# A change to a kernel

A Trainium2 kernel in raw Bass for eight cores. Each change is traced through the code before it is run; then its result is given, and at the end why.

## The inputs

From the reference program:

~~~python
kernel_name = 'mk_sandwich_d1_jaxref_1024_85deba'
def setup_inputs(seed: int = 0):
    np.random.seed(seed)
    _w = jnp.asarray
    def _L0_attn_setup():
        import jax, jax.numpy as jnp
        import numpy as np
        B, S, D = (4, 2048, 1024)
        KD, VD = (1024, 1024)
        key = jax.random.key(seed)
        ks = jax.random.split(key, 9)
        sc_in = 1.0 / np.sqrt(D)
        sc_v = 1.0 / np.sqrt(VD)
        return {'x': jax.random.normal(ks[0], (B, S, D), dtype=jnp.float32), 'Wq': jax.random.normal(ks[1], (KD, D), dtype=jnp.float32) * sc_in, 'bq': jax.random.normal(ks[2], (KD,), dtype=jnp.float32) * 0.01, 'Wk': jax.random.normal(ks[3], (KD, D), dtype=jnp.float32) * sc_in, 'bk': jax.random.normal(ks[4], (KD,), dtype=jnp.float32) * 0.01, 'Wv': jax.random.normal(ks[5], (VD, D), dtype=jnp.float32) * sc_in, 'bv': jax.random.normal(ks[6], (VD,), dtype=jnp.float32) * 0.01, 'Wo': jax.random.normal(ks[7], (D, VD), dtype=jnp.float32) * sc_v, 'bo': jax.random.normal(ks[8], (D,), dtype=jnp.float32) * 0.01}
    _L0_attn_in = _L0_attn_setup()
    def _L0_ffn_setup():
        import jax, jax.numpy as jnp
        import numpy as np
        INT4_QMAX = 7.0
        def simulate_quantize_int4(w):
            scale = jnp.max(jnp.abs(w)) / INT4_QMAX
            q = jnp.clip(jnp.round(w / scale), -8.0, 7.0)
            return q * scale
        key = jax.random.key(seed)
        k_x, k_w, k_bias, k_a, k_b = jax.random.split(key, 5)
        d_in, features, rank = (1024, 1024, 16)
        x = jax.random.normal(k_x, (4, 8192, d_in), dtype=jnp.float32)
        kernel = jax.random.normal(k_w, (d_in, features), dtype=jnp.float32)
        bias = jax.random.normal(k_bias, (features,), dtype=jnp.float32)
        a = jax.random.normal(k_a, (d_in, rank), dtype=jnp.float32) * (1.0 / np.sqrt(d_in))
        b = jax.random.normal(k_b, (rank, features), dtype=jnp.float32) * 0.01
        return {'x': x, 'kernel': kernel, 'bias': bias, 'a': a, 'b': b}
    _L0_ffn_in = _L0_ffn_setup()
    _d = {
        "L0_attn_x": _L0_attn_in["x"],
        "L0_attn_Wq": _L0_attn_in["Wq"],
        "L0_attn_bq": _L0_attn_in["bq"],
        "L0_attn_Wk": _L0_attn_in["Wk"],
        "L0_attn_bk": _L0_attn_in["bk"],
        "L0_attn_Wv": _L0_attn_in["Wv"],
        "L0_attn_bv": _L0_attn_in["bv"],
        "L0_attn_Wo": _L0_attn_in["Wo"],
        "L0_attn_bo": _L0_attn_in["bo"],
        "L0_ffn_kernel": _L0_ffn_in["kernel"],
        "L0_ffn_bias": _L0_ffn_in["bias"],
        "L0_ffn_a": _L0_ffn_in["a"],
        "L0_ffn_b": _L0_ffn_in["b"],
    }
    _x0 = _d["L0_attn_x"]
    _d["L0_attn_x"] = jax.random.normal(jax.random.fold_in(jax.random.key(seed), 1), (16, 4096, 1024), dtype=_x0.dtype)
    del _x0
    return _d
~~~

## The kernel

This version passes the check below. Parts that the changes do not touch are left out, as marked.

~~~python
import numpy as np
from contextlib import ExitStack
import concourse.bass as bass
import concourse.mybir as mybir
from concourse.bass_utils import run_bass_kernel_spmd
F32 = mybir.dt.float32
BF16 = mybir.dt.bfloat16
AF = mybir.ActivationFunctionType
ALU = mybir.AluOpType
AX = mybir.AxisListType
D = 1024
SEQ = 4096
NSEQ = 2
EPS = 1e-5
NEGBIG = -1.0e30
MAGIC = 12582912.0
AORD = [(1, g) for g in range(7, -1, -1)] + [(0, g) for g in range(7, -1, -1)]
NA = 4 * len(AORD)
def a_steps():
    out = [("WL", k, 1) for k in range(4)] + [("T", n) for n in range(4)]
    out += [("WL", k, 1) for k in range(4, 8)] + [("WL", k, 0) for k in range(8)] + [("BO",)]
    out += [("C", k, 1) for k in range(8)] + [("J", n) for n in range(4)] + [("C", k, 0) for k in range(8)]
# ... lines 23 to 67 left out
ASTEPS = a_steps()
JDONE = {_n: _i + 1 for _i, _n in enumerate(st[1] for st in ASTEPS if st[0] == "J")}
BORD = [(0, t) for t in (19, 31, 10, 30, 0, 29, 11, 28, 1, 27, 12, 26, 2, 25, 13, 24, 3, 23, 14, 22, 4, 21, 9, 20, 5, 18, 8, 17,
# ... lines 71 to 73 left out
FIRST = {}
# ... lines 75 to 77 left out
LAST = {_g: max(_i for _i, (_s, _t) in enumerate(BORD) if _s == 0 and _t >= 4 * _g) for _g in range(8)}
RELOAD = {}
# ... lines 80 to 82 left out
def pieces(i):
    n = BORD[i][1] + 1
    return [(0, n)] if n <= 12 else [(0, n // 2), (n // 2, n)]
NB = len(BORD)
NPC = [len(pieces(i)) for i in range(NB)]
CP = [sum(NPC[:i]) for i in range(NB + 1)]
NCH = [(t + 4) // 4 for _, t in BORD]
CS = [sum(NCH[:i]) for i in range(NB + 1)]
def slot_of(seq, g):
    return g if seq == 0 else 7 - g
def pair_ring():
    uses = [("u", 0)]
    for st in ASTEPS:
        if st[0] == "bo":
            uses.append(("bo", 0))
        elif st[0] in ("N", "V"):
            uses.append((st[0], st[1]))
    return uses
PUSE = pair_ring()
PNUM = {k: n for n, k in enumerate(PUSE)}
def build_nc():
    nc = bass.Bass("TRN2", target_bir_lowering=False, dynamic_dma_scratch_size=1024)
    x_in = nc.dram_tensor("x", [NSEQ, SEQ, D], F32, kind="ExternalInput").ap()
    w_h = {n: nc.dram_tensor(n, [D, D], F32, kind="ExternalInput").ap()
           for n in ("wq", "wk", "wv", "woT", "fk")}
    bc_h = {n: nc.dram_tensor(n, [128, 8], F32, kind="ExternalInput").ap() for n in ("bq", "bk", "bv")}
    bo_h = nc.dram_tensor("bo", [128, D], F32, kind="ExternalInput").ap()
    fbias_h = nc.dram_tensor("fbias", [1, D], F32, kind="ExternalInput").ap()
    fa_h = nc.dram_tensor("fa", [128, 128], F32, kind="ExternalInput").ap()
    fb_h = nc.dram_tensor("fb", [16, D], F32, kind="ExternalInput").ap()
    y_out = nc.dram_tensor("y", [NSEQ, SEQ, D], F32, kind="ExternalOutput").ap()
    g_scr = nc.dram_tensor("g_scr", [NSEQ, 32, 128, 1024], BF16, kind="Internal").ap()
    h_scr = nc.dram_tensor("h_scr", [8, 128, 4096], BF16, kind="Internal").ap()
    v_scr = nc.dram_tensor("v_scr", [8, 128, 4096], BF16, kind="Internal").ap()
    ident_f_h = nc.inline_tensor(np.eye(128, dtype=np.float32), "ident_f").ap()
# ... lines 118 to 121 left out
    with ExitStack() as ctx:
        ec = ctx.enter_context
        def sb(name, cols, dt, parts=128):
            return ec(nc.sbuf_tensor(name, [parts, cols], dt))
        def over(name, cols, dt):
            with nc.sbuf_tensor(name, [128, cols], dt) as t:
                pass
            return t
        with nc.sbuf_tensor("wqb", [128, 8192], BF16) as wqb, nc.sbuf_tensor("wkb", [128, 8192], BF16) as wkb:
            pass
        with nc.sbuf_tensor("wvb", [128, 8192], BF16) as wvb:
            pass
        with nc.sbuf_tensor("fbst", [128, 1024], F32) as fbst:
            pass
        hT = sb("hT", 8 * 4096, BF16)
        wst = over("wst", 16384, F32)
        V = sb("V", 8 * 4096, BF16)
        woTb = over("woTb", 8192, BF16)
        W = sb("W", 8192, BF16)
        with nc.sbuf_tensor("M", [128, 8192], BF16) as M:
            with nc.sbuf_tensor("hP", [128, 4096], BF16) as hP, nc.sbuf_tensor("bkB", [128, 1024], BF16) as bkB, \
                    nc.sbuf_tensor("bvB", [128, 1024], BF16) as bvB, nc.sbuf_tensor("bqb", [128, 8], BF16) as bqb:
                pass
            with nc.sbuf_tensor("N", [128, 8192], BF16) as N, nc.sbuf_tensor("Gst", [128, 4096], BF16) as Gst, \
                    nc.sbuf_tensor("u", [128, 1024], F32) as u, nc.sbuf_tensor("h", [128, 3072], BF16) as h:
                pass
        SA = sb("SA", 4096, F32)
        P = sb("P", 4096, BF16)
        PT = sb("PT", 2 * 4096, BF16)
        h2 = sb("h2", 2 * 1024, BF16)
        h2T = sb("h2T", 2 * 1024, BF16)
        ec(nc.sbuf_tensor("gap", [128, 1024], BF16))
        a_f = over("a_f", 128, F32)
        with nc.sbuf_tensor("junk", [128, 1024], BF16) as junk, nc.sbuf_tensor("boT", [128, 1024], F32) as boT:
            pass
        Gq = sb("Gq", 3 * 1024, BF16)
        xr = sb("xr", 4 * 1024, F32)
        mask = sb("mask", 128, F32)
        a_bf = sb("a_bf", 256, BF16)
        identf = over("identf", 128, F32)
        B4 = sb("B4", 1024, BF16)
        xaT = sb("xaT", 256, BF16)
        one16 = sb("one16", 1, F32)
        cq = sb("cq", 64, F32)
        st = sb("st", 4 * 64, F32)
        stA = sb("stA", 4 * 24, F32)
        g0 = sb("g0", 9, F32)
        fq = sb("fq", 32, F32)
        mhalf = sb("mhalf", 1, F32)
        onesf = sb("onesf", 128, F32, 1)
        bcol = sb("bcol", 24, F32)
        def ps(name, cols, dt):
            return ec(nc.psum_tensor(name, [128, cols], dt))
        S0, S1, S2, X0 = ps("S0", 512, F32), ps("S1", 512, F32), ps("S2", 512, F32), ps("X0", 512, F32)
        O = ps("O", 1024, F32)
        F = ps("F", 1024, F32)
        SR, PP = (S0, S1, S2), (O, F)
        MB = (S0[:], S1[:], S2[:], X0[:], O[:, 0:512], O[:, 512:1024], F[:, 0:512], F[:, 512:1024])
        def sem(name):
            return ec(nc.semaphore(name))
        cst_ld, fb_ld, bo_ld = sem("cst_ld"), sem("fb_ld"), sem("bo_ld")
        w_ld = [sem(f"w_ld{i}") for i in range(16)]
        bias_d, castq_d, castk_d, castv_d, casto_d, ones_d = (
            sem(n) for n in ("bias_d", "castq_d", "castk_d", "castv_d", "casto_d", "ones_d"))
        m_d, m_eva, m_evv, u_d, u_ev, gc_d, gc_ev, bo_d, bo_ev, n_d, n_ev = (
            sem(n) for n in ("m_d", "m_eva", "m_evv", "u_d", "u_ev", "gc_d", "gc_ev", "bo_d", "bo_ev", "n_d", "n_ev"))
        xa_ld = [sem(f"xa_ld{i}") for i in range(4)]
        a_bn, a_ag, a_ve, a_r, a_nb, h_d, c_d, c0_d = (
            sem(n) for n in ("a_bn", "a_ag", "a_ve", "a_r", "a_nb", "h_d", "c_d", "c0_d"))
        g_d, g_ev, v_d, v_ev = (sem(n) for n in ("g_d", "g_ev", "v_d", "v_ev"))
        gst_st = [sem(f"gst_st{i}") for i in range(4)]
        hs_st = [sem(f"hs_st{i}") for i in range(8)]
        vs_st = [sem(f"vs_st{i}") for i in range(8)]
        fm_d, fq_d, fs_d, fw_d, fz_d, fb4_d = (sem(n) for n in ("fm_d", "fq_d", "fs_d", "fw_d", "fz_d", "fb4_d"))
        gq_ld = [sem(f"gq_ld{i}") for i in range(3)]
        x_ld = [sem(f"x_ld{i}") for i in range(4)]
        y_st = [sem(f"y_st{i}") for i in range(4)]
        hl_ld = [sem(f"hl_ld{i}") for i in range(8)]
        vl_ld = [sem(f"vl_ld{i}") for i in range(8)]
        s_d, abs_d, mk_d, mx_d, mm_d, nm_d, exp_d, pv_d = (
            sem(n) for n in ("s_d", "abs_d", "mk_d", "mx_d", "mm_d", "nm_d", "exp_d", "pv_d"))
        ob_d, oa_d, oe_d, or_d, om_d, x1_d, xb_d, xg_d, r2_d, n2_d = (
            sem(n) for n in ("ob_d", "oa_d", "oe_d", "or_d", "om_d", "x1_d", "xb_d", "xg_d", "r2_d", "n2_d"))
        h2_d, xp_d, xa_ev, ff_d = (sem(n) for n in ("h2_d", "xp_d", "xa_ev", "ff_d"))
        hx_tr = [sem(f"hx_tr{i}") for i in range(4)]
        h2_tr = [sem(f"h2_tr{i}") for i in range(2)]
        pt_tr = [[sem(f"pt_tr{i}{p}") for p in range(2)] for i in range(2)]
        ol_d, ov_d, xv_d, fv_d, fb_d, fg_d, fr_d, fn_d, z_d, cf_d, y_d = (
            sem(n) for n in ("ol_d", "ov_d", "xv_d", "fv_d", "fb_d", "fg_d", "fr_d", "fn_d", "z_d", "cf_d", "y_d"))
        def pair_free(e, num):
            if num == 0:
                e.wait_ge(m_evv, 7)
                return
            if num == 1:
                e.wait_ge(m_eva, 8)
                e.wait_ge(m_evv, 8)
                return
            kind, i = PUSE[num - 2]
            if kind == "u":
# ... lines 221 to 225 left out
            else:
                e.wait_ge(v_ev, i + 1)
        def sA(n, lo, hi=None):
            b = (n % 4) * 24
            return stA[:, b + lo:b + (lo + 1 if hi is None else hi)]
        def sB(i, lo, hi=None):
            b = (i % 4) * 64
            return st[:, b + lo:b + (lo + 1 if hi is None else hi)]
        def xs(i):
            return xr[:, (i % 4) * 1024:(i % 4 + 1) * 1024]
        def hs(n):
            return hP[:, n * 1024:(n + 1) * 1024] if n < 4 else h[:, (n % 3) * 1024:(n % 3 + 1) * 1024]
        def a_slot(n):
            seq, g = AORD[n // 4]
            return g, 4 * g + n % 4
        block = ec(nc.Block())
        def tensor_prog(t):
            for k in range(8):
                t.wait_ge(castq_d, k + 1)
                t.wait_ge(castk_d, k + 1)
                for c in range(8):
                    mm = t.matmul(out=MB[c], lhsT=wqb[:, k * 1024 + c * 128:k * 1024 + (c + 1) * 128],
                                  rhs=wkb[:, k * 1024:k * 1024 + 512], start=(k == 0), stop=(k == 7))
                    if k == 7:
                        mm.then_inc(m_d, 1)
            for k in range(8):
                for c in range(8):
                    if k == 0:
                        t.wait_ge(m_evv if c % 2 else m_eva, c // 2 + 1)
                    mm = t.matmul(out=MB[c], lhsT=wqb[:, k * 1024 + c * 128:k * 1024 + (c + 1) * 128],
                                  rhs=wkb[:, k * 1024 + 512:k * 1024 + 1024], start=(k == 0), stop=(k == 7))
                    if k == 7:
                        mm.then_inc(m_d, 1)
            t.wait_ge(bias_d, 4)
            t.wait_ge(m_evv, 5)
# ... lines 261 to 264 left out
            for k in range(8):
                mm = t.matmul(out=S0[:, 8:9], lhsT=bkB[:, k * 128:(k + 1) * 128], rhs=bqb[:, k:k + 1],
                              start=(k == 0), stop=(k == 7))
            mm.then_inc(gc_d, 1)
            pair_free(t, 0)
            for hh in range(2):
                for k in range(8):
                    mm = t.matmul(out=O[:, hh * 512:(hh + 1) * 512], lhsT=bkB[:, k * 128:(k + 1) * 128],
                                  rhs=wqb[:, k * 1024 + hh * 512:k * 1024 + (hh + 1) * 512],
                                  start=(k == 0), stop=(k == 7))
            mm.then_inc(u_d, 1)
            for step in ASTEPS:
                tensor_a(t, *step)
# ... lines 278 to 286 left out
        def tensor_a(t, kind, a=0, c=0):
            if kind == "G":
# ... lines 289 to 299 left out
                if c == 0:
                    for k in range(4):
                        t.wait_ge(hx_tr[k], 16 * (a + 1))
                for dc in range(8):
                    mm = t.matmul(out=SR[n % 3][:], lhsT=M[:, dc * 1024 + c * 128:dc * 1024 + (c + 1) * 128],
                                  rhs=hT[:, g * 4096 + dc * 512:g * 4096 + (dc + 1) * 512],
                                  start=(dc == 0), stop=(dc == 7))
                mm.then_inc(g_d, 1)
            elif kind == "bo":
                num = PNUM["bo", 0]
                pair_free(t, num)
                t.wait_ge(casto_d, 8)
                for hh in range(2):
                    for k in range(8):
                        mm = t.matmul(out=PP[num % 2][:, hh * 512:(hh + 1) * 512], lhsT=bvB[:, k * 128:(k + 1) * 128],
                                      rhs=woTb[:, k * 1024 + hh * 512:k * 1024 + (hh + 1) * 512],
                                      start=(k == 0), stop=(k == 7))
                mm.then_inc(bo_d, 1)
            elif kind == "N":
                num = PNUM["N", a]
                pair_free(t, num)
                t.wait_ge(castv_d, 8)
                for k in range(8):
                    for hh in range(2):
                        mm = t.matmul(out=PP[num % 2][:, hh * 512:(hh + 1) * 512],
                                      lhsT=wvb[:, k * 1024 + a * 128:k * 1024 + (a + 1) * 128],
                                      rhs=woTb[:, k * 1024 + hh * 512:k * 1024 + (hh + 1) * 512],
                                      start=(k == 0), stop=(k == 7))
                mm.then_inc(n_d, 1)
            elif kind == "V":
                n = a
# ... lines 331 to 335 left out
                for dc in range(8):
                    for hh in range(2):
                        mm = t.matmul(out=PP[num % 2][:, hh * 512:(hh + 1) * 512],
                                      lhsT=hT[:, g * 4096 + dc * 512 + (n % 4) * 128:g * 4096 + dc * 512 + (n % 4 + 1) * 128],
                                      rhs=N[:, dc * 1024 + hh * 512:dc * 1024 + (hh + 1) * 512],
                                      start=(dc == 0), stop=(dc == 7))
                mm.then_inc(v_d, 1)
            elif kind == "Q":
                if a == 0:
                    t.wait_ge(fs_d, 1)
                    t.transpose(out=X0[0:1, 0:128], in_=fq[:, 8:9], identity=identf[:]).then_inc(fq_d, 1)
                else:
                    t.wait_ge(ones_d, 1)
# ... lines 349 to 351 left out
        def ffn_bank(i, hh):
            if i == NB - 3:
                return SR[hh][:]
            return (O if i == NB - 2 else F)[:, hh * 512:(hh + 1) * 512]
        def values_pair(i):
            return F if i == NB - 1 else O
        def pt_use(i, p):
            return sum(NPC[j] > p for j in range(i % 2, i, 2))
        def scores(t, i):
            seq, tile = BORD[i]
            t.wait_ge(gq_ld[i % 3], 16 * (i // 3 + 1))
            for c in range(NCH[i]):
# ... lines 364 to 366 left out
                if j < 3:
                    t.wait_ge(g_ev, 126 + j)
                else:
                    t.wait_ge(abs_d, j - 2)
                if seq and FIRST[seq, c] == i:
                    t.wait_ge(hl_ld[sl], 16)
                for dc in range(8):
                    mm = t.matmul(out=SR[(j + 2) % 3][:, 0:wd], lhsT=Gq[:, (i % 3) * 1024 + dc * 128:(i % 3) * 1024 + (dc + 1) * 128],
                                  rhs=hT[:, sl * 4096 + dc * 512:sl * 4096 + dc * 512 + wd],
                                  start=(dc == 0), stop=(dc == 7))
                mm.then_inc(s_d, 1)
        def values(t, i):
            seq, tile = BORD[i]
            if i == NB - 1:
                t.wait_ge(z_d, NB - 3)
            elif i:
                t.wait_ge(x1_d, i)
            else:
                t.wait_ge(v_ev, NA)
            for h0, h1 in ((0, 1), (1, 2)) if i == NB - 1 else ((0, 2),):
                for blk in range(tile + 1):
                    for p, (lo, hi) in enumerate(pieces(i)):
                        if blk == lo:
                            t.wait_ge(pt_tr[i % 2][p], 16 * (pt_use(i, p) + 1))
                    sl = slot_of(seq, blk // 4)
                    if seq and blk % 4 == 0 and FIRST[seq, blk // 4] == i:
                        t.wait_ge(vl_ld[sl], 16)
                    for hh in range(h0, h1):
                        mm = t.matmul(out=values_pair(i)[:, hh * 512:(hh + 1) * 512],
                                      lhsT=PT[:, (i % 2) * 4096 + blk * 128:(i % 2) * 4096 + (blk + 1) * 128],
                                      rhs=V[:, sl * 4096 + (blk % 4) * 1024 + hh * 512:sl * 4096 + (blk % 4) * 1024 + (hh + 1) * 512],
                                      start=(blk == 0), stop=(blk == tile))
                mm.then_inc(pv_d, 1)
        def ffn(t, i):
            o = (i % 2) * 1024
            t.wait_ge(h2_tr[i % 2], 16 * (i // 2 + 1))
            if i:
                t.wait_ge(xa_ev, i)
            for dc in range(8):
                q = 32 * (dc % 4)
                mm = t.matmul(out=X0[q:q + 32, 0:128], lhsT=a_bf[:, dc * 32:(dc + 1) * 32],
                              rhs=h2T[:, o + dc * 128:o + (dc + 1) * 128], start=(dc < 4), stop=(dc >= 4),
                              tile_position=(0, q))
            mm.then_inc(xp_d, 1)
            if i == NB - 3:
                t.wait_ge(abs_d, CS[NB])
            elif i > NB - 3:
                t.wait_ge(x1_d, i + 1)
            elif i:
                t.wait_ge(z_d, i)
            else:
                t.wait_ge(v_ev, NA)
                t.wait_ge(fw_d, 8)
                t.wait_ge(fb4_d, 1)
            for h0, h1 in ((0, 1), (1, 2)) if i == NB - 1 else ((0, 2),):
                for dc in range(8):
                    for hh in range(h0, h1):
                        t.matmul(out=ffn_bank(i, hh), lhsT=h2T[:, o + dc * 128:o + (dc + 1) * 128],
                                 rhs=W[:, dc * 1024 + hh * 512:dc * 1024 + (hh + 1) * 512], start=(dc == 0), stop=False)
                t.wait_ge(xa_ev, i + 1)
                for hh in range(h0, h1):
                    mm = t.matmul(out=ffn_bank(i, hh), lhsT=xaT[:, (i % 2) * 128:(i % 2 + 1) * 128],
                                  rhs=B4[:, hh * 512:(hh + 1) * 512], start=False, stop=True)
                mm.then_inc(ff_d, 1)
        def vector_prog(v):
            v.memset(a_bf[:], 0.0).then_inc(bias_d, 1)
# ... lines 433 to 437 left out
            for n in range(4):
                stats(v, n)
            v.wait_ge(cst_ld, 16 * 7)
            v.wait_ge(bias_d, 1)
            v.tensor_copy(out=a_bf.ap().rearrange("p (dc r) -> p dc r", r=32)[:, :, 0:16],
                          in_=a_f.ap().rearrange("p (dc r) -> p dc r", r=16)).then_inc(bias_d, 1)
            v.tensor_copy(out=bqb[:], in_=bcol[:, 0:8]).then_inc(bias_d, 1)
            for dst, c0 in ((bkB, 8), (bvB, 16)):
# ... lines 446 to 449 left out
            v.wait_ge(gc_d, 1)
            v.tensor_scalar_mul(out=g0[:], in0=S0[:, 0:9], scalar1=1.0 / 32.0).then_inc(gc_ev, 1)
            v.wait_ge(u_d, 1)
            v.tensor_scalar_mul(out=u[:], in0=O[:], scalar1=1.0 / 32.0).then_inc(u_ev, 1)
            for step in ASTEPS:
                vector_a(v, *step)
            for i in range(-1, NB):
                first = i + 1 >= NB or BORD[i + 1][1] < 2
                early = first or NCH[i + 1] <= 3
                here = i >= 2 and i < NB - 1
                if 0 <= i - 1:
                    attn_stats(v, i - 1)
                    if first and here:
                        xa_evac(v, i - 2)
                    attn_out(v, i - 1)
                    if early and not first and here:
                        xa_evac(v, i - 2)
                    attn_out2(v, i - 1)
                if i + 1 < NB:
                    row_max(v, i + 1, i - 2 if here and not early else None)
                if here:
                    ffn_out(v, i - 2)
            attn_stats(v, NB - 1)
            xa_evac(v, NB - 3)
            attn_out(v, NB - 1)
            attn_out2(v, NB - 1)
            xa_evac(v, NB - 2)
            ffn_out(v, NB - 3)
            ffn_stats(v, NB - 2)
            xa_evac(v, NB - 1)
            ffn_sum(v, NB - 2)
            ffn_stats(v, NB - 1)
            ffn_sum(v, NB - 1)
        def m_evac_v(v, hh):
            for c in (0, 4, 5, 6) if hh else (1, 3, 5, 7):
                v.wait_ge(m_d, 8 * hh + c + 1)
                v.tensor_scalar_mul(out=M[:, c * 1024 + hh * 512:c * 1024 + (hh + 1) * 512], in0=MB[c],
                                    scalar1=1.0 / 32.0).then_inc(m_evv, 1)
        def stats(v, n):
            xt = xs(n)
            v.wait_ge(xa_ld[n % 4], 16 * (n // 4 + 1))
            if n >= 4:
                v.wait_ge(h_d, n - 3)
            v.bn_stats(out=sA(n, 0, 6), in_=xt[:, 0:512])
            v.bn_stats(out=sA(n, 6, 12), in_=xt[:, 512:1024]).then_inc(a_bn, 1)
            v.wait_ge(a_bn, n + 1)
            v.bn_aggr(out=sA(n, 12, 14), in_=sA(n, 0, 12)).then_inc(a_ag, 1)
        def vector_a(v, kind, a=0, c=0):
            if kind == "L":
                stats(v, a)
            elif kind == "C" and c == 0 and a % 2:
                merge_cast(v, a, c)
            elif kind == "J":
# ... lines 503 to 507 left out
                if JDONE[n] > 1:
                    v.wait_ge(c_d, JDONE[n] - 1)
                    v.wait_ge(c0_d, JDONE[n] - 1)
                else:
                    v.wait_ge(bias_d, 4)
                v.scalar_tensor_tensor(out=junk[:], in0=hs(n), scalar=1.0, in1=u[:],
# ... lines 514 to 542 left out
            elif kind == "Q" and a == 0:
                v.wait_ge(fq_d, 1)
                v.tensor_reduce(out=fq[0:1, 9:10], in_=X0[0:1, 0:128], axis=AX.X, op=ALU.max).then_inc(fs_d, 1)
                v.wait_ge(fs_d, 2)
                v.reciprocal(out=fq[0:1, 10:11], in_=fq[0:1, 9:10]).then_inc(fs_d, 1)
# ... lines 548 to 552 left out
            elif kind == "Q":
                v.wait_ge(fq_d, 2)
                v.tensor_copy(out=fq[:, 16:18], in_=X0[:, 128:130]).then_inc(fs_d, 1)
                v.wait_ge(fs_d, 6)
            elif kind == "ZB":
# ... lines 558 to 565 left out
        def row_max(v, i, xa):
            seq, tile = BORD[i]
            for c in range(NCH[i]):
                wd = min(512, 128 * (tile + 1) - 512 * c)
                if c == NCH[i] - 1 and xa is not None:
                    xa_evac(v, xa)
                v.wait_ge(abs_d, CS[i] + c + 1)
                if c == NCH[i] - 1:
                    dg = SA[:, tile * 128:(tile + 1) * 128]
                    v.tensor_add(out=dg, in0=dg, in1=mask[:]).then_inc(mk_d, 1)
                    v.wait_ge(mk_d, i + 1)
                v.reduce_max(out=sB(i, 54 + c), in_=SA[:, c * 512:c * 512 + wd], axis=AX.X).then_inc(mx_d, 1)
            v.wait_ge(mx_d, CS[i + 1])
            if NCH[i] > 1:
                v.reduce_max(out=sB(i, 53), in_=sB(i, 54, 54 + NCH[i]), axis=AX.X).then_inc(mm_d, 1)
                src = sB(i, 53)
            else:
                v.tensor_copy(out=sB(i, 53), in_=sB(i, 54)).then_inc(mm_d, 1)
                src = sB(i, 53)
            v.wait_ge(mm_d, i + 1)
            v.tensor_scalar_mul(out=sB(i, 62), in0=src, scalar1=-1.0).then_inc(nm_d, 1)
        def xa_evac(v, i):
            v.wait_ge(xp_d, i + 1)
            if i >= 2:
                v.wait_ge(ff_d, i - 1)
            v.tensor_scalar_add(out=xaT[:, (i % 2) * 128:(i % 2 + 1) * 128], in0=X0[:, 0:128],
                                scalar1=one16[:]).then_inc(xa_ev, 1)
        def attn_stats(v, i):
            v.wait_ge(pv_d, i + 1)
            v.bn_stats(out=sB(i, 0, 6), in_=values_pair(i)[:, 0:512])
            if i == NB - 1:
                v.wait_ge(pv_d, NB + 1)
            v.bn_stats(out=sB(i, 6, 12), in_=values_pair(i)[:, 512:1024]).then_inc(ob_d, 1)
            v.wait_ge(ob_d, i + 1)
            v.bn_aggr(out=sB(i, 12, 14), in_=sB(i, 0, 12)).then_inc(oa_d, 1)
        def attn_out(v, i):
            v.wait_ge(x_ld[i % 4], 16 * (i // 4 + 1))
            v.wait_ge(or_d, i + 1)
            v.scalar_tensor_tensor(out=xs(i), in0=values_pair(i)[:], scalar=sB(i, 15), in1=xs(i), op0=ALU.mult,
                                   op1=ALU.add).then_inc(x1_d, 1)
        def attn_out2(v, i):
            v.wait_ge(x1_d, i + 1)
            v.bn_stats(out=sB(i, 20, 26), in_=xs(i)[:, 0:512])
            v.bn_stats(out=sB(i, 26, 32), in_=xs(i)[:, 512:1024]).then_inc(xb_d, 1)
            v.wait_ge(xb_d, i + 1)
            v.bn_aggr(out=sB(i, 32, 34), in_=sB(i, 20, 32)).then_inc(xg_d, 1)
        def ffn_stats(v, i):
            v.wait_ge(ff_d, i + 1)
            v.bn_stats(out=sB(i, 36, 42), in_=ffn_bank(i, 0))
            if i == NB - 1:
                v.wait_ge(ff_d, NB + 1)
            v.bn_stats(out=sB(i, 42, 48), in_=ffn_bank(i, 1)).then_inc(fb_d, 1)
            v.wait_ge(fb_d, i + 1)
            v.bn_aggr(out=sB(i, 48, 50), in_=sB(i, 36, 48)).then_inc(fg_d, 1)
        def ffn_sum(v, i):
            v.wait_ge(fr_d, i + 1)
            if i not in (NB - 3, NB - 1):
                v.scalar_tensor_tensor(out=xs(i), in0=(O if i == NB - 2 else F)[:], scalar=sB(i, 50), in1=xs(i), op0=ALU.mult,
                                       op1=ALU.add).then_inc(z_d, 1)
                return
            for hh in range(2):
                xh = xs(i)[:, hh * 512:(hh + 1) * 512]
                r = v.scalar_tensor_tensor(out=xh, in0=ffn_bank(i, hh), scalar=sB(i, 50), in1=xh, op0=ALU.mult, op1=ALU.add)
                if hh or i == NB - 1:
                    r.then_inc(z_d, 1)
        def ffn_out(v, i):
            ffn_stats(v, i)
            ffn_sum(v, i)
        def scalar_prog(s):
            for dst, src in ((mask, mask_h), (a_f, fa_h), (one16, one16_h), (identf, ident_f_h)):
                s.dma_start(out=dst[:], in_=src).then_inc(cst_ld, 16)
            for i, n in enumerate(("bq", "bk", "bv")):
                s.dma_start(out=bcol[:, 8 * i:8 * i + 8], in_=bc_h[n]).then_inc(cst_ld, 16)
            for k in range(8):
                s.wait_ge(w_ld[2 * k + 1], 16)
                s.activation(out=wkb[:, k * 1024:(k + 1) * 1024], in_=wst[:, (2 * k + 1) * 1024:(2 * k + 2) * 1024],
                             func=AF.Identity, scale=1.0).then_inc(castk_d, 1)
            m_evac_s(s, 0)
            for n in range(4):
                ln1(s, n)
            m_evac_s(s, 1)
            for step in ASTEPS:
                scalar_a(s, *step)
            for i in range(-1, NB + 1):
                if 0 <= i + 1 < NB:
                    for c in range(min(5, NCH[i + 1])):
                        scores_abs(s, i + 1, c)
                        if c == min(2, NCH[i + 1]) - 1 and i >= 3:
                            finish_y(s, i - 3)
                        if c == 0 and i in RELOAD:
                            reload(s, *RELOAD[i])
                elif i == NB - 1:
                    finish_y(s, i - 3)
                if 0 <= i - 1 < NB:
                    s.wait_ge(n2_d, i)
                    if i - 1 >= 2:
                        s.wait_ge(h2_tr[(i - 1) % 2], 16 * ((i - 1) // 2))
                    s.activation(out=h2[:, ((i - 1) % 2) * 1024:((i - 1) % 2 + 1) * 1024], in_=xs(i - 1), func=AF.Identity,
                                 bias=sB(i - 1, 35), scale=sB(i - 1, 34)).then_inc(h2_d, 1)
                if 0 <= i + 1 < NB:
                    for c in range(5, NCH[i + 1]):
                        scores_abs(s, i + 1, c)
                    softmax(s, i + 1)
            finish_y(s, NB - 3)
            finish_y(s, NB - 2)
            s.wait_ge(cf_d, NB)
            for hh in range(2):
                xh = xs(NB - 1)[:, hh * 512:(hh + 1) * 512]
                s.wait_ge(z_d, NB + hh)
                s.activation(out=xh, in_=xh, func=AF.Identity, bias=sB(NB - 1, 52), scale=1.0).then_inc(y_d, 1)
        def finish_y(s, i):
            s.wait_ge(z_d, i + 1)
            s.wait_ge(cf_d, i + 1)
            s.activation(out=xs(i), in_=xs(i), func=AF.Identity, bias=sB(i, 52), scale=1.0).then_inc(y_d, 1)
            seq, tile = BORD[i]
            s.wait_ge(y_d, i + 1)
            s.dma_start(out=y_out[seq, tile * 128:(tile + 1) * 128, :], in_=xs(i)).then_inc(y_st[i % 4], 16)
        def reload(s, sl, values):
            s.wait_ge(pv_d, LAST[sl] + 1)
            if values:
                s.wait_ge(vs_st[7 - sl], 16)
                s.dma_start(out=V[:, sl * 4096:(sl + 1) * 4096], in_=v_scr[7 - sl]).then_inc(vl_ld[sl], 16)
            else:
                s.wait_ge(hs_st[7 - sl], 16)
                s.dma_start(out=hT[:, sl * 4096:(sl + 1) * 4096], in_=h_scr[7 - sl]).then_inc(hl_ld[sl], 16)
        def m_evac_s(s, hh):
            for c in (1, 2, 3, 7) if hh else (0, 2, 4, 6):
                s.wait_ge(m_d, 8 * hh + c + 1)
                s.activation(out=M[:, c * 1024 + hh * 512:c * 1024 + (hh + 1) * 512], in_=MB[c], func=AF.Identity,
                             scale=1.0 / 32.0).then_inc(m_eva, 1)
        def ln1(s, n):
            s.wait_ge(a_nb, n + 1)
            if n >= 7:
                s.wait_ge(hx_tr[(n - 3) % 4], 16 * ((n - 3) // 4 + 1))
                s.wait_ge(c_d, JDONE[n - 3])
            s.activation(out=hs(n), in_=xs(n),
                         func=AF.Identity, bias=sA(n, 15), scale=sA(n, 14)).then_inc(h_d, 1)
        def scalar_a(s, kind, a=0, c=0):
            if kind == "H":
                ln1(s, a)
            elif kind == "C" and c == 1 and a < 4:
                s.wait_ge(w_ld[2 * a + 1], 32)
                s.activation(out=woTb[:, a * 1024:(a + 1) * 1024], in_=wst[:, (2 * a + 1) * 1024:(2 * a + 2) * 1024],
                             func=AF.Identity, scale=1.0).then_inc(casto_d, 1)
            elif kind == "G":
                n = 8 * a + c
# ... lines 712 to 716 left out
                s.activation(out=dst, in_=SR[n % 3].ap().rearrange("p (tl j) -> p tl j", tl=4), func=AF.Identity,
                             bias=g0[:, c:c + 1], scale=1.0).then_inc(g_ev, 1)
                if c % 2:
                    seq, g = AORD[a]
# ... lines 721 to 729 left out
            elif kind == "N":
                s.wait_ge(n_d, a + 1)
                if a == 0:
                    s.wait_ge(c_d, max(JDONE[n] for n in range(4)))
                    for k in range(4):
                        s.wait_ge(hx_tr[k], 16)
                s.activation(out=N[:, a * 1024:(a + 1) * 1024], in_=PP[PNUM["N", a] % 2][:], func=AF.Identity,
                             scale=1.0).then_inc(n_ev, 1)
        def scores_abs(s, i, c):
            seq, tile = BORD[i]
            j = CS[i] + c
            wd = min(512, 128 * (tile + 1) - 512 * c)
            s.wait_ge(s_d, j + 1)
            if c == 0:
                if i:
                    s.wait_ge(exp_d, CP[i])
                else:
                    s.wait_ge(c0_d, NA)
            s.activation(out=SA[:, c * 512:c * 512 + wd], in_=SR[(j + 2) % 3][:, 0:wd], func=AF.Abs,
                         bias=cq[:, seq * 32 + tile:seq * 32 + tile + 1], scale=1.0).then_inc(abs_d, 1)
        def softmax(s, i):
            s.wait_ge(nm_d, i + 1)
            for p, (lo, hi) in enumerate(pieces(i)):
                if p == 0 and i:
                    for q in range(NPC[i - 1]):
                        s.wait_ge(pt_tr[(i - 1) % 2][q], 16 * (pt_use(i - 1, q) + 1))
                s.activation(out=P[:, lo * 128:hi * 128], in_=SA[:, lo * 128:hi * 128], func=AF.Exp, bias=sB(i, 62),
                             scale=1.0, accum_out=sB(i, (63, 17)[p])).then_inc(exp_d, 1)
        def sync_prog(sp):
            for k in range(8):
                for j, wn in enumerate(("wq", "wk")):
                    sp.dma_start(out=wst[:, (2 * k + j) * 1024:(2 * k + j + 1) * 1024],
                                 in_=w_h[wn][k * 128:(k + 1) * 128, :]).then_inc(w_ld[2 * k + j], 16)
            for n in range(4):
                xa_load(sp, n)
            for step in ASTEPS:
                sync_a(sp, *step)
            for k in range(4):
                sp.wait_ge(gst_st[k], 16 * max(stored(0), stored(1)))
            sp.wait_ge(c_d, NA)
            g_load(sp, 0)
            sp.wait_ge(h_d, NA)
            for i in range(4):
                x_load(sp, i)
            sp.wait_ge(v_ev, NA)
            g_load(sp, 1)
            for k in range(4):
                sp.wait_ge(gst_st[k], 16 * 16)
            g_load(sp, 2)
            for i in range(-1, NB + 2):
                if 0 <= i - 1 < NB:
                    j = i - 1
                    sp.wait_ge(h2_d, j + 1)
                    if j >= 2:
                        sp.wait_ge(ff_d, j - 1)
                    sp.dma_start(out=h2T[:, (j % 2) * 1024:(j % 2 + 1) * 1024].rearrange("p (c j) -> p c j", c=8),
                                 in_=h2[:, (j % 2) * 1024:(j % 2 + 1) * 1024], transpose=True).then_inc(h2_tr[j % 2], 16)
                if 0 <= i + 1 < NB:
                    j = i + 1
                    if j + 3 < NB:
                        sp.wait_ge(s_d, CS[j + 1])
                        g_load(sp, j + 3)
                    if j >= 2:
                        sp.wait_ge(pv_d, j - 1)
                    if j == 0:
                        sp.wait_ge(v_ev, NA)
                    for p, (lo, hi) in enumerate(pieces(j)):
                        sp.wait_ge(exp_d, CP[j] + p + 1)
                        o = (j % 2) * 4096
                        sp.dma_start(out=PT[:, o + lo * 128:o + hi * 128].rearrange("p (c j) -> p c j", j=128),
                                     in_=P[:, lo * 128:hi * 128], transpose=True).then_inc(pt_tr[j % 2][p], 16)
                if 0 <= i - 3 and i + 1 < NB:
# ... lines 802 to 804 left out
            for hh in range(2):
                sp.wait_ge(y_d, NB + hh)
                sp.dma_start(out=y_out[seq, tile * 128:(tile + 1) * 128, hh * 512:(hh + 1) * 512],
                             in_=xs(NB - 1)[:, hh * 512:(hh + 1) * 512]).then_inc(y_st[3], 16)
            for k in range(4):
                sp.wait_ge(y_st[k], 16 * (NB // 4 + (k == 3)))
        def xa_load(sp, n):
            seq, g = AORD[n // 4]
            tt = 4 * g + n % 4
            if n >= 4:
                sp.wait_ge(h_d, n - 3)
            sp.dma_start(out=xs(n), in_=x_in[seq, tt * 128:(tt + 1) * 128, :]).then_inc(xa_ld[n % 4], 16)
        def merge_load(sp, k, j):
            if j == 0:
                sp.wait_ge(castq_d, k + 1)
            else:
                sp.wait_ge(castk_d, k + 1)
            sp.dma_start(out=wst[:, (2 * k + j) * 1024:(2 * k + j + 1) * 1024],
                         in_=w_h["woT" if j else "wv"][k * 128:(k + 1) * 128, :]).then_inc(w_ld[2 * k + j], 16)
        def merge_cast(e, k, j):
            e.wait_ge(w_ld[2 * k + j], 32)
            if j == 0:
                e.wait_ge(u_d, 1)
            e.tensor_copy(out=(woTb if j else wvb)[:, k * 1024:(k + 1) * 1024],
                          in_=wst[:, (2 * k + j) * 1024:(2 * k + j + 1) * 1024]).then_inc(casto_d if j else castv_d, 1)
        def x_load(sp, i):
            seq, tile = BORD[i]
            sp.dma_start(out=xs(i), in_=x_in[seq, tile * 128:(tile + 1) * 128, :]).then_inc(x_ld[i % 4], 16)
        def stored(i):
            seq, tile = BORD[i]
            return AORD.index((seq, tile // 4)) + 1
        def g_load(sp, i):
            seq, tile = BORD[i]
            sp.dma_start(out=Gq[:, (i % 3) * 1024:(i % 3 + 1) * 1024], in_=g_scr[seq, tile]).then_inc(gq_ld[i % 3], 16)
        def sync_a(sp, kind, a=0, c=0):
            if kind == "T":
# ... lines 841 to 853 left out
                if n >= 4:
                    sp.wait_ge(hx_tr[n % 4], 16 * (n // 4))
                sp.dma_start(out=dst, in_=hs(n), transpose=True).then_inc(hx_tr[n % 4], 16)
            elif kind == "X":
                xa_load(sp, a)
# ... lines 859 to 862 left out
            elif kind == "HS":
                g = AORD[a][1]
                for k in range(4):
                    sp.wait_ge(hx_tr[k], 16 * (a + 1))
                sp.dma_start(out=h_scr[g], in_=hT[:, g * 4096:(g + 1) * 4096]).then_inc(hs_st[g], 16)
            elif kind == "FK":
# ... lines 869 to 895 left out
        def ln1_scale(g, n):
            g.wait_ge(a_ag, n + 1)
            if n >= 4:
                g.wait_ge(h_d, n - 3)
            g.tensor_scalar_add(out=sA(n, 17), in0=sA(n, 13), scalar1=EPS).then_inc(a_ve, 1)
            g.wait_ge(a_ve, n + 1)
            g.tensor_tensor(out=sA(n, 14), in0=sA(n, 17), in1=mhalf[:], op=ALU.pow).then_inc(a_r, 1)
            g.wait_ge(a_r, n + 1)
            g.tensor_scalar(out=sA(n, 15), in0=sA(n, 12), scalar1=sA(n, 14), scalar2=-1.0, op0=ALU.mult,
                            op1=ALU.mult).then_inc(a_nb, 1)
        def attn_scale(g, i):
# ... lines 907 to 927 left out
            g.tensor_scalar(out=sB(i, 35), in0=sB(i, 32), scalar1=sB(i, 34), scalar2=-1.0, op0=ALU.mult,
                            op1=ALU.mult).then_inc(n2_d, 1)
        def ffn_scale(g, i):
            g.wait_ge(fg_d, i + 1)
            g.tensor_add(out=sB(i, 53), in0=sB(i, 49), in1=fq[:, 17:18]).then_inc(fv_d, 1)
            g.wait_ge(fv_d, i + 1)
            g.tensor_tensor(out=sB(i, 50), in0=sB(i, 53), in1=mhalf[:], op=ALU.pow).then_inc(fr_d, 1)
            g.wait_ge(fr_d, i + 1)
            g.tensor_scalar(out=sB(i, 51), in0=sB(i, 48), scalar1=sB(i, 50), scalar2=-1.0, op0=ALU.mult,
                            op1=ALU.mult).then_inc(fn_d, 1)
            g.wait_ge(fn_d, i + 1)
            g.tensor_add(out=sB(i, 52), in0=sB(i, 51), in1=sB(i, 16)).then_inc(cf_d, 1)
# ... lines 940 to 945 left out
_CACHE = {}
def lay_out(inputs):
    def f32(name):
        return np.ascontiguousarray(np.asarray(inputs[name], dtype=np.float32))
    def cols(name):
        return np.ascontiguousarray(f32(name).reshape(8, 128).T)
# ... lines 952 to 978 left out
~~~

## The check

Each version is built for the chip and then run in the instruction-level simulator with its race detector on. The run must end, and the outputs must be finite and agree with the reference within bounds. A version can fail by a data race, a semaphore race, a deadlock, NaN or inf, wrong values, a read of memory that it has not written, or a refusal by the build. The simulator fills memory that was never written with NaN and refuses most reads of bytes that still belong to an earlier tile.

## Change 1, to the kernel above

~~~diff
--- before.py
+++ after.py
@@ -150,6 +150,8 @@
         PT = sb("PT", 2 * 4096, BF16)
         h2 = sb("h2", 2 * 1024, BF16)
         h2T = sb("h2T", 2 * 1024, BF16)
+        with nc.sbuf_tensor("identf2", [128, 128], F32) as identf2, nc.sbuf_tensor("identb2", [128, 128], BF16) as identb2:
+            pass
         ec(nc.sbuf_tensor("gap", [128, 1024], BF16))
         a_f = over("a_f", 128, F32)
         with nc.sbuf_tensor("junk", [128, 1024], BF16) as junk, nc.sbuf_tensor("boT", [128, 1024], F32) as boT:
@@ -172,7 +174,10 @@
         bcol = sb("bcol", 24, F32)
         def ps(name, cols, dt):
             return ec(nc.psum_tensor(name, [128, cols], dt))
-        S0, S1, S2, X0 = ps("S0", 512, F32), ps("S1", 512, F32), ps("S2", 512, F32), ps("X0", 512, F32)
+        S0, S1 = ps("S0", 512, F32), ps("S1", 512, F32)
+        with nc.psum_tensor("T1", [128, 1024], BF16) as T1:
+            pass
+        S2, X0 = ps("S2", 512, F32), ps("X0", 512, F32)
         O = ps("O", 1024, F32)
         F = ps("F", 1024, F32)
         SR, PP = (S0, S1, S2), (O, F)
@@ -186,6 +191,7 @@
         m_d, m_eva, m_evv, u_d, u_ev, gc_d, gc_ev, bo_d, bo_ev, n_d, n_ev = (
             sem(n) for n in ("m_d", "m_eva", "m_evv", "u_d", "u_ev", "gc_d", "gc_ev", "bo_d", "bo_ev", "n_d", "n_ev"))
         xa_ld = [sem(f"xa_ld{i}") for i in range(4)]
+        tp_d, tp_eva, tp_evv, idb_d = sem("tp_d"), sem("tp_eva"), sem("tp_evv"), sem("idb_d")
         a_bn, a_ag, a_ve, a_r, a_nb, h_d, c_d, c0_d = (
             sem(n) for n in ("a_bn", "a_ag", "a_ve", "a_r", "a_nb", "h_d", "c_d", "c0_d"))
         g_d, g_ev, v_d, v_ev = (sem(n) for n in ("g_d", "g_ev", "v_d", "v_ev"))
@@ -397,9 +403,27 @@
                                       rhs=V[:, sl * 4096 + (blk % 4) * 1024 + hh * 512:sl * 4096 + (blk % 4) * 1024 + (hh + 1) * 512],
                                       start=(blk == 0), stop=(blk == tile))
                 mm.then_inc(pv_d, 1)
+        def last_h2_transposed(t):
+            t.wait_ge(abs_d, CS[NB])
+            t.wait_ge(idb_d, 1)
+            for dc in range(8):
+                if dc % 4 == 0:
+                    t.wait_ge(h2_d, NB + dc // 4)
+                mm = t.transpose(out=T1[:, dc * 128:(dc + 1) * 128], in_=h2[:, ((NB - 1) % 2) * 1024 + dc * 128:
+                                                                          ((NB - 1) % 2) * 1024 + (dc + 1) * 128], identity=identb2[:])
+                if dc % 4 == 3:
+                    mm.then_inc(tp_d, 1)
+        def last_h2_half(h):
+            o = ((NB - 1) % 2) * 1024 + 512 * h
+            return h2T[:, o:o + 512], T1[:, 512 * h:512 * h + 512]
         def ffn(t, i):
             o = (i % 2) * 1024
-            t.wait_ge(h2_tr[i % 2], 16 * (i // 2 + 1))
+            if i == NB - 1:
+                last_h2_transposed(t)
+                t.wait_ge(tp_eva, 1)
+                t.wait_ge(tp_evv, 1)
+            else:
+                t.wait_ge(h2_tr[i % 2], 16 * (i // 2 + 1))
             if i:
                 t.wait_ge(xa_ev, i)
             for dc in range(8):
@@ -474,11 +498,15 @@
             attn_out(v, NB - 1)
             attn_out2(v, NB - 1)
             xa_evac(v, NB - 2)
-            ffn_out(v, NB - 3)
+            ffn_stats(v, NB - 3)
+            v.wait_ge(tp_d, 2)
+            v.wait_ge(ff_d, NB - 2)
+            dst, src = last_h2_half(1)
+            v.tensor_copy(out=dst, in_=src).then_inc(tp_evv, 1)
+            ffn_sum(v, NB - 3)
+            xa_evac(v, NB - 1)
             ffn_stats(v, NB - 2)
-            xa_evac(v, NB - 1)
-            ffn_sum(v, NB - 2)
-            ffn_stats(v, NB - 1)
+            ffn_stats(v, NB - 1, NB - 2)
             ffn_sum(v, NB - 1)
         def m_evac_v(v, hh):
             for c in (0, 4, 5, 6) if hh else (1, 3, 5, 7):
@@ -609,10 +637,11 @@
             v.bn_stats(out=sB(i, 26, 32), in_=xs(i)[:, 512:1024]).then_inc(xb_d, 1)
             v.wait_ge(xb_d, i + 1)
             v.bn_aggr(out=sB(i, 32, 34), in_=sB(i, 20, 32)).then_inc(xg_d, 1)
-        def ffn_stats(v, i):
+        def ffn_stats(v, i, between=None):
             v.wait_ge(ff_d, i + 1)
             v.bn_stats(out=sB(i, 36, 42), in_=ffn_bank(i, 0))
             if i == NB - 1:
+                ffn_sum(v, between)
                 v.wait_ge(ff_d, NB + 1)
             v.bn_stats(out=sB(i, 42, 48), in_=ffn_bank(i, 1)).then_inc(fb_d, 1)
             v.wait_ge(fb_d, i + 1)
@@ -656,7 +685,21 @@
                             reload(s, *RELOAD[i])
                 elif i == NB - 1:
                     finish_y(s, i - 3)
-                if 0 <= i - 1 < NB:
+                if i == 4:
+                    s.wait_ge(cst_ld, 16 * 8)
+                    s.activation(out=identb2[:], in_=identf2[:], func=AF.Identity, scale=1.0).then_inc(idb_d, 1)
+                if i - 1 == NB - 1:
+                    s.wait_ge(n2_d, NB)
+                    s.wait_ge(h2_tr[(NB - 1) % 2], 16 * ((NB - 1) // 2))
+                    for h in range(2):
+                        o = ((NB - 1) % 2) * 1024 + 512 * h
+                        s.activation(out=h2[:, o:o + 512], in_=xs(NB - 1)[:, 512 * h:512 * h + 512], func=AF.Identity,
+                                     bias=sB(NB - 1, 35), scale=sB(NB - 1, 34)).then_inc(h2_d, 1)
+                    s.wait_ge(tp_d, 1)
+                    s.wait_ge(ff_d, NB - 2)
+                    dst, src = last_h2_half(0)
+                    s.activation(out=dst, in_=src, func=AF.Identity, scale=1.0).then_inc(tp_eva, 1)
+                elif 0 <= i - 1 < NB:
                     s.wait_ge(n2_d, i)
                     if i - 1 >= 2:
                         s.wait_ge(h2_tr[(i - 1) % 2], 16 * ((i - 1) // 2))
@@ -771,13 +814,16 @@
             sp.wait_ge(h_d, NA)
             for i in range(4):
                 x_load(sp, i)
+            for k in range(4):
+                sp.wait_ge(hx_tr[k], 16 * (NA // 4))
+            sp.dma_start(out=identf2[:], in_=ident_f_h).then_inc(cst_ld, 16)
             sp.wait_ge(v_ev, NA)
             g_load(sp, 1)
             for k in range(4):
                 sp.wait_ge(gst_st[k], 16 * 16)
             g_load(sp, 2)
             for i in range(-1, NB + 2):
-                if 0 <= i - 1 < NB:
+                if 0 <= i - 1 < NB - 1:
                     j = i - 1
                     sp.wait_ge(h2_d, j + 1)
                     if j >= 2:
~~~

### Trace

1. The hunks, in order.
- SBUF: `identf2` [128,128] F32 and `identb2` [128,128] BF16 are allocated and freed, so they alias `gap`.
- PSUM: `T1` [128,1024] BF16 is allocated and freed after S1, so it aliases S2.
- New semaphores `tp_d`, `tp_eva`, `tp_evv`, `idb_d`.
- `last_h2_transposed`: eight PE transposes of h2 into T1. `ffn(t, NB-1)` waits on `tp_eva` and `tp_evv` in place of `h2_tr`.
- Vector tail: reordered, with a copy of T1 columns 512..1024 into h2T.
- `ffn_stats` gains `between`.
- Scalar: casts identf2 to identb2 at i == 4, writes the last h2 in two halves, copies T1 columns 0..512 into h2T.
- Sync: loads identf2 on `cst_ld` and drops the last h2 DMA transpose.

2. Constants. The final wait is `16 * (NB // 4 + (k == 3))` on four rotating slots, and x has 2 × 32 tiles, so NB = 64. Then (NB-1) % 2 = 1, and the last h2 and h2T slot is columns 1024..2048. The order of `ffn` calls lies in tensor_prog, which is left out; `xp_d` and `ff_d` counts imply ascending i.

3. SBUF aliasing. identf2 takes 512 bytes and identb2 256 bytes per partition, 768 in all, inside the 2048 bytes of `gap`. The total does not grow. Does an earlier overlay reach `gap`? From M's start the overlay runs M 16384, N 16384, Gst 8192, u 4096, h 6144: h spans 45056..51200. The permanent tiles run SA 16384, P 8192, PT 16384, h2 4096, h2T 4096 = 49152. So `gap` is 49152..51200, which is slot 2 of `h`, and the new tiles lie on it.

4. Is h slot 2 free before identf2 is loaded? NA = 64. The writers are `ln1`, covered by `sp.wait_ge(h_d, NA)`. The readers are the "J" step and the "T" transposes. `sp.wait_ge(c_d, NA)` precedes the load and the new loop waits `hx_tr[k]` ≥ 16 × 16 = 256, all sixteen transposes per semaphore. The line that increments `c_d` is left out, but `ln1` uses it as the release of h. That closes the load.

5. `cst_ld`. Seven loads give 112 and the new one gives 128. The vector wait at 112 is in the prologue, and `h_d` ≥ 64 depends on later vector stats, so the eighth DMA issues after that wait has passed. The scalar wait at 128 needs all eight. identb2 is then written after the load, which follows step 4's waits, and the PE reads it after `idb_d` ≥ 1.

6. Operands. T1 is 1024 × 2 = 2048 bytes, one bank, bank 2. The Trainium skill, "PSUM — Partial Sum Buffer", states that transposes write the input dtype uncast, so a bf16 output is legal; each run is 128 elements, even and 4-byte aligned (dc = 0 at byte 0, dc = 7 at byte 1792). Input and identity are both bf16. Scalar and vector reads of bf16 PSUM are legal.

7. Earlier users of S2. Scores use `SR[(j + 2) % 3]`; `t.wait_ge(abs_d, CS[NB])` covers the last abs read. `ffn_bank(61, hh)` uses `SR[0]` and `SR[1]` only, so S2 is free for T1.

8. h2 halves. Tiles 0..62 bring `h2_d` to 63; the halves bring 64 and 65. The PE waits for 64 at dc = 0 and 65 at dc = 4, which match. The scalar wait `h2_tr[1]` ≥ 16 × 31 = 496 counts odd tiles 1..61, the last reader of slot 1. The final value of `h2_tr[1]` is now 496, and no printed wait asks for more.

9. h2T slot 1 was last read by `ffn(61)`. Both copies wait `ff_d` ≥ 62, which is the completion of that call. The readers in `ffn(63)` wait on `tp_eva` and `tp_evv`. Closed.

10. The T1 accesses. `tp_d` reaches 1 after dc = 3 and 2 after dc = 7. The scalar copy reads T1 bytes 0..1024 after `s.wait_ge(tp_d, 1)`. Transposes dc = 4..7 write bytes 1024..2048 of the same bank on all 128 partitions. Is anything ordering them against that read? They wait only `h2_d` ≥ 65, which the scalar engine raises before its copy. The copy does not wait for `tp_d` ≥ 2, and its other wait, `ff_d` ≥ 62, is from an earlier PE call. So the PE write and the scalar read of bank 2 are unordered.

11. The vector copy reads T1 bytes 1024..2048 after `tp_d` ≥ 2, which orders it after the PE. Is it ordered against the scalar copy? The vector engine does not wait `tp_eva` and the scalar engine does not wait `tp_evv`. The same PSUM page says two engines on one bank and quadrant collide even at disjoint columns and even read against read, with wrong data. This is a second unordered pair on bank 2.

12. Deadlock in the tail. Vector order: `xa_evac(62)`, `ffn_stats(61)`, copy, `ffn_sum(61)`. The copy needs `tp_d` = 2, so the PE must pass `ffn(62)`, which needs `xa_ev` 63 and `x1_d` 63, both given earlier. The transposes need `h2_d` 65: scalar i = 63 runs `finish_y(60)` (`z_d` 61, from the loop), and i = 64 needs `n2_d` 64. gpsimd_prog is left out, so its order of `attn_scale(63)` against `ffn_scale` cannot be traced; `fg_d` 62 comes before the copy, `fg_d` 63 after it. Nothing printed forms a cycle.

13. Reordered tail. `xa_evac(63)` needs `xp_d` 64, which needs `tp_evv`, already issued, and `xa_ev` 63. Counts of `z_d`: `ffn_sum(61)` gives 62, `ffn_sum(62)` inside `ffn_stats(63, 62)` gives 63, `ffn_sum(63)` gives 64 and 65, as the scalar waits expect. `ffn_sum(62)` reads O after `ff_d` 63 was passed in `ffn_stats(62)`. The first `bn_stats` of tile 63 reads F's first bank after `ff_d` 64 while the PE writes the second bank, a different one.

14. Weighing. Aliasing, counts and operand rules close. What remains is bank 2: the scalar read against transposes 4..7 (step 10) and against the vector read (step 11). The lack of ordering holds on every schedule, since no semaphore links those pairs; step 10 would be met first. A deadlock through the unseen gpsimd order is only possible. The forecast is a PSUM bank conflict, reported as a data race, unless the detector compares byte ranges only, in which case the disjoint halves would pass.

Verdict before the run: it fails with a data race (chance of passing: 30 in 100).

### Result

The version failed with a data race.

~~~text
PsumBankConflict: PSUM bank conflict (core 0): Activation READ(T1) and the earlier PE WRITE(T1) both use PSUM bank 2, partitions 0-31, and nothing orders them: the earlier instruction is PE instruction #8472 and engine Activation is only synchronized with PE instructions through #8468.
Prior Instruction I-9620 :  PE Matmult out=[dt.bfloat16@T1_set+896:[[1024, 128], [1, 128]]] in=[dt.bfloat16@identb2_set:[[128, 128], [1, 128]], dt.bfloat16@h2_set+1920:[[2048, 128], [1, 128]]] start_tensor_calc=True stop_tensor_calc=True is_transpose=True tile_size=(128, 128) tile_position=(0, 0)  update:S[tp_d]++1
Current Instruction I-15465 : ACT Activation out=[dt.bfloat16@h2T_set+1024:[[2048, 128], [1, 512]]] in=[dt.bfloat16@T1_set:[[1024, 128], [1, 512]], 0, 1, 0] func=ActivationFunctionType.Identity  update:S[tp_eva]++1
~~~

## Trying a fix

Steps 10 and 11 found it: I-9620 is the dc = 7 transpose (`T1_set+896`, PE #8472), while I-15465 reads columns 0..512, ordered only through #8468, dc = 3. The halves need separate banks: F's first is free once `x1_d` reaches 64, curing both pairs while keeping the copies parallel.

~~~diff
--- before.py
+++ after.py
@@ -180,4 +180,6 @@
         S2, X0 = ps("S2", 512, F32), ps("X0", 512, F32)
         O = ps("O", 1024, F32)
+        with nc.psum_tensor("T2", [128, 1024], BF16) as T2:
+            pass
         F = ps("F", 1024, F32)
         SR, PP = (S0, S1, S2), (O, F)
@@ -407,8 +409,9 @@
             t.wait_ge(abs_d, CS[NB])
             t.wait_ge(idb_d, 1)
+            t.wait_ge(x1_d, NB)
             for dc in range(8):
                 if dc % 4 == 0:
                     t.wait_ge(h2_d, NB + dc // 4)
-                mm = t.transpose(out=T1[:, dc * 128:(dc + 1) * 128], in_=h2[:, ((NB - 1) % 2) * 1024 + dc * 128:
+                mm = t.transpose(out=(T1, T2)[dc // 4][:, (dc % 4) * 128:(dc % 4 + 1) * 128], in_=h2[:, ((NB - 1) % 2) * 1024 + dc * 128:
                                                                           ((NB - 1) % 2) * 1024 + (dc + 1) * 128], identity=identb2[:])
                 if dc % 4 == 3:
@@ -416,5 +419,5 @@
         def last_h2_half(h):
             o = ((NB - 1) % 2) * 1024 + 512 * h
-            return h2T[:, o:o + 512], T1[:, 512 * h:512 * h + 512]
+            return h2T[:, o:o + 512], (T1, T2)[h][:, 0:512]
         def ffn(t, i):
             o = (i % 2) * 1024
~~~

The scalar copy reads bank 2 after transposes 0..3, the vector copy bank 6 after 4..7, and neither bank has another user then. T2 aliases F: `x1_d` 64 ends the reads of the last values, and `ffn(63)` writes F only after `tp_evv` 1. PSUM does not grow. The new wait asks for an increment the vector engine issues before its T2 copy, so it adds no cycle. The left-out gpsimd order remains a risk. Chance of passing: 88 in 100.

The patched version passed the check.

The pass bears out the split into two banks and shows that no deadlock or wrong value was hidden behind the conflict; the patched version was not run on a chip. It cures the fault and keeps both parallel copies. `t.wait_ge(x1_d, NB)` was not tested alone: `h2_d` ≥ 64 likely implies it through the left-out gpsimd lines, and `ffn(63)` asks for it anyway before it writes F.

## Why change 1 failed

The Trainium skill, "PSUM — Partial Sum Buffer", gives the rule: two engines on one bank and quadrant collide even at disjoint columns. A chip would be harmed when the two overlap, with a collision error and wrong reads. Before the change the last h2 was transposed by a DMA from SBUF to SBUF and touched no PSUM bank, and S2 had no user after the last scores were read.

The trace in hindsight. Step 10 decided it, and step 11 holds by the same rule. The result settles the doubt in step 14: for two engines' accesses to PSUM the detector works by bank and quadrant, not by byte range. The failing run stopped at step 10's pair, so it does not show whether the detector would flag the two reads of step 11; the patched version puts them in different banks. Its pass also closes the deadlock left open in step 12. Steps 2, 4 and 12 rested on left-out lines: the order of `ffn` calls, the increment of `c_d`, and gpsimd_prog.

To carry over. When a PE result is evacuated in halves as each half completes, compute the bank of each half in bytes: a reader must be ordered against every PE write to its bank and quadrant, and two readers on different engines need different banks or quadrants, or an order between them.
